# A change to a kernel

A Trainium2 kernel in raw Bass for eight cores. Each change is traced through the code before it is run; then its result is given, and at the end why.

## The inputs

From the reference program:

~~~python
kernel_name = 'mk_seq_preln_d1_jaxref_2048_0dc755'
~~~

The reference program's inputs, by name, type and shape, before any split over the cores:

~~~text
L0_attn_x: float32 [2, 4096, 2048]
L0_attn_wq: float32 [2048, 2048]
L0_attn_wk: float32 [2048, 512]
L0_attn_wv: float32 [2048, 512]
L0_attn_wo: float32 [2048, 2048]
L0_ffn_w_gate: float32 [8192, 2048]
L0_ffn_w_up: float32 [8192, 2048]
L0_ffn_w_down: float32 [2048, 8192]
~~~

## The kernel

This version passes the check below. Parts that the changes do not touch are left out, as marked.

~~~python
import numpy as np
from contextlib import ExitStack
import concourse.bass as bass
import concourse.mybir as mybir
from concourse.bass_utils import run_bass_kernel_spmd
from concourse.alu_op_type import AluOpType as OP
F32 = mybir.dt.float32
BF16 = mybir.dt.bfloat16
I32 = mybir.dt.int32
AF = mybir.ActivationFunctionType
AX = mybir.AxisListType.X
B, T, DM = 2, 4096, 2048
# ... lines 13 to 16 left out
KCH = DM // 128
# ... lines 18 to 21 left out
NTOK = 1024
NT = NTOK // 128
def build_nc():
    nc = bass.Bass("TRN2", target_bir_lowering=False)
    ctx = ExitStack()
    TE, VE, SE, SY, GP = nc.tensor, nc.vector, nc.scalar, nc.sync, nc.gpsimd
    def dram(name, shape, dt, kind):
        return nc.dram_tensor(name, shape, dt, kind=kind).ap()
    d_xq = dram("xq_rows", [NTOK, DM], F32, "ExternalInput")
    d_xkv = dram("x_kv", [T, DM], F32, "ExternalInput")
# ... lines 32 to 42 left out
    d_out = dram("out", [NTOK, DM], F32, "ExternalOutput")
    d_h = dram("h_spill", [FI // 128, 128, NTOK], F32, "Internal")
    d_rsp = dram("res_spill", [NTOK, DM], F32, "Internal")
# ... lines 46 to 49 left out
    def sem(name):
        return ctx.enter_context(nc.semaphore(name))
    def sb(stack, name, shape, dt):
        return stack.enter_context(nc.sbuf_tensor(name, shape, dt))
    def ps(stack, name, shape, dt):
        return stack.enter_context(nc.psum_tensor(name, shape, dt))
    def place(name, off, shape, dt):
        with ExitStack() as stack:
            if off:
                sb(stack, name + "_below", [128, off // 2], BF16)
            return sb(stack, name, shape, dt)
    K = 1024
    pbar = sem("pbar")
    bars = [0]
    def barrier():
        bars[0] += 5
        TE.drain().then_inc(pbar, 1)
        VE.drain().then_inc(pbar, 1)
        SE.drain().then_inc(pbar, 1)
        GP.drain().then_inc(pbar, 1)
        SY.drain().then_inc(pbar, 1)
        TE.wait_ge(pbar, bars[0])
        VE.wait_ge(pbar, bars[0])
        SE.wait_ge(pbar, bars[0])
        GP.wait_ge(pbar, bars[0])
        SY.wait_ge(pbar, bars[0])
    ident_s = sb(ctx, "ident_s", [128, 128], BF16)
    identf_s = sb(ctx, "identf_s", [128, 128], F32)
    eps_s = sb(ctx, "eps_s", [128, 1], F32)
    wacc = sb(ctx, "wacc", [128, 240], F32)
    wsml = sb(ctx, "wsml", [128, 16], F32)
# ... lines 81 to 88 stand in the diff
        SE.dma_start(out=buf[:, (a % 2) * 2048:(a % 2 + 1) * 2048],
                     in_=abs_src[a]).then_inc(abs_in[a % 2], 16)
    def abs_sum(a, buf, end):
        sl = buf[:, (a % 2) * 2048:(a % 2 + 1) * 2048]
        SE.wait_ge(abs_in[a % 2], 16 * (a // 2 + 1))
        SE.activation(sl, sl, AF.Abs, accum_out=wacc[:, a:a + 1]).then_inc(abs_done, 1)
# ... lines 95 to 101 stand in the diff
    first_group = [groups.index((ci, 0)) for ci in range(NCI)] + [NG]
    tiles_in = [[] for _ in range(NG)]
    loads_in = [[] for _ in range(NG)]
    blocks_in = [[] for _ in range(NG)]
    spread_after = {}
    for ci in range(1, NCI):
        f = first_group[ci - 1]
        at = 5 if ci == 1 else f
        spread_after[at] = ci
        for t in range(4):
            tiles_in[1 + t if ci == 1 else f - 4 + t].append(4 * ci + t)
            loads_in[at + (0, 0, 3, 4)[t]].append(4 * ci + t)
            blocks_in[at + (2, 3, 5, 6)[t]].append(4 * ci + t)
    tile_order = (7, 0, 6, 1, 5, 2, 4, 3)
    last_order = (3, 2, 1, 0, 4, 5, 6, 7)
    units = [(g, i) for g in range(KVH) for i in (tile_order if g < KVH - 1 else last_order)]
    steps = [(u, g, i, c) for u, (g, i) in enumerate(units) for c in range(i + 1)]
    NS = len(steps)
    first_step, last_step = {}, {}
    for s, (u, g, i, c) in enumerate(steps):
        first_step.setdefault(u, s)
        last_step[u] = s
    GSTEPS = NS // KVH
    LE, LT = 8, 10
    RING = 11
    passes = [(half, ob) for half in range(2) for ob in range(4)]
# ... lines 128 to 137 left out
    at_o = {n: m for m, (kind, n) in enumerate(staged) if kind == "o"}
    at_f = {n: m for m, (kind, n) in enumerate(staged) if kind == "f"}
    at_d = {n: m for m, (kind, n) in enumerate(staged) if kind == "d"}
# ... lines 141 to 146 left out
    def stages():
        stp = ExitStack()
        x_sb = place("x_sb", 0, [128, DM], F32)
# ... lines 150 to 152 left out
        x_first = place("x_first", 56 * K, [128, 4 * DM], F32)
# ... lines 154 to 193 left out
        def item_dst(i, x):
            kind, n = items[i]
            if kind == "q":
# ... lines 197 to 201 left out
        def tile_rows(j):
            return d_xq[j * 128:(j + 1) * 128, :] if j < 8 else d_xkv[(j - 8) * 128:(j - 7) * 128, :]
        def sync_p():
            def load_x(j):
                if j < 4:
                    SY.dma_start(out=x_first[:, j * DM:(j + 1) * DM],
                                 in_=tile_rows(j)).then_inc(xf_in[j], 16)
                    return
                for e in (2 * j, 2 * j + 1):
                    if e >= 10:
                        SY.wait_ge(x_free, e - 9)
                    SY.dma_start(out=x_sb[:, (e % 2) * 1024:(e % 2 + 1) * 1024],
                                 in_=tile_rows(j)[:, (e % 2) * 1024:(e % 2 + 1) * 1024]
                                 ).then_inc(x_in[e % 2], 16)
# ... lines 216 to 222 left out
            def load_w(i):
                kind, n = items[i]
                if i >= 3:
                    SY.wait_ge(w_lo, i - 2)
                src = d_wq[n % 16] if kind == "q" else (d_wk, d_wv)[n // 4][n % 4]
                SY.dma_start(out=item_src(i), in_=src).then_inc(w_in[i % 3], 16)
            def store(g):
                ci, gi = groups[g]
                SY.wait_ge(p_lo, g + 1)
                for x in range(2):
                    if ci < 2:
                        dst = d_q[x][gi, :, ci * 512:(ci + 1) * 512]
                    elif gi < 4:
# ... lines 236 to 242 left out
            load_x(0)
            load_x(1)
            SY.dma_start(out=identf_s[:, :], in_=d_identf).then_inc(s_cst, 16)
            SY.dma_start(out=ident_s[:, :], in_=d_ident).then_inc(s_cst, 16)
            load_x(2)
            load_x(3)
# ... lines 249 to 254 left out
            load_x(4)
            for g in range(NG):
# ... lines 257 to 262 left out
                if g + 1 < NG:
                    for j in tiles_in[g + 1]:
                        if j > 4:
                            load_x(j)
# ... lines 267 to 291 left out
        def tensor_p():
# ... lines 293 to 306 left out
            for g, (ci, gi) in enumerate(groups):
                if ci < 2:
                    TE.wait_ge(w_lo, item_of_q[g] + 1)
                elif g == 32:
# ... lines 311 to 348 left out
        def scalar_p():
# ... lines 350 to 364 left out
            def weight_hi(i):
                kind, n = items[i]
                SE.wait_ge(w_in[i % 3], 16 * (i // 3 + 1))
                if kind == "q" and n >= 2:
# ... lines 369 to 380 left out
            for g in range(NG):
# ... lines 382 to 387 left out
                if g == abs_first:
                    SE.wait_ge(w_lo, len(items))
                    abs_load(0, wf)
                    abs_load(1, wf)
                if abs_first < g < NG - 3 and abs_next < ABS_P:
                    abs_sum(abs_next, wf, ABS_P)
# ... lines 394 to 401 left out
                if abs_first < g < NG - 3 and g % 2 == 0 and abs_next < ABS_P:
                    abs_sum(abs_next, wf, ABS_P)
                    abs_next += 1
            assert abs_next == ABS_P
        def vector_p():
            def stats(j):
                c = 24 * (j % 2)
                for e in (2 * j, 2 * j + 1):
                    if j < 4:
                        VE.wait_ge(xf_in[j], 16)
                        x = x_first[:, j * DM:(j + 1) * DM]
# ... lines 413 to 478 left out
                ci = n // 4
                if n in (2, 3):
                    GP.wait_ge(tf_in[n - 2], 16)
                else:
                    GP.wait_ge(t_in[n % 2], 16 * (n // 2 if n >= 4 else 1))
                if n % 4 == 0 or n == 2:
                    GP.wait_ge(m_copied, ci + 1)
                x = by_token(block_src(n))
                GP.tensor_tensor(x, x, mean_b[:, :].unsqueeze(1).to_broadcast([128, 4, 512]),
                                 op=OP.subtract).then_inc(y_sub, 1)
        stp.close()
        st = ExitStack()
        kb = [[place(f"kb{x}{i}", o * K, [128, T], BF16) for i, o in enumerate(oo)]
              for x, oo in (("h", (0, 40)), ("l", (8, 48)))]
        qb = [place(f"qb{x}", o * K, [128, 3 * 512], BF16) for x, o in (("h", 16), ("l", 19))]
        mask_s = place("mask_s", 22 * K, [128, CH], BF16)
        cm = place("cm", 23 * K, [128, 16 * 4], F32)
        nb = place("nb", 23 * K + 256, [128, 2 * 4], F32)
        dn = place("dn", 23 * K + 288, [128, 2 * 32], F32)
        ds = place("ds", 23 * K + 544, [128, 4], F32)
        rd = place("rd", 23 * K + 576, [128, 2 * 4], F32)
        vb = [[place(f"vb{x}{i}", o * K, [128, T], BF16) for i, o in enumerate(oo)]
              for x, oo in (("h", (24, 168)), ("l", (32, 176)))]
        s_ring = place("s_ring", 56 * K, [128, RING * 2048], F32)
        of = place("of", 144 * K, [128, 512], F32)
        rbs = place("rbs", 146 * K, [128, 512], F32)
# ... lines 505 to 517 stand in the diff
        a_t, a_hi, a_lo, a_v = sem("a_t"), sem("a_hi"), sem("a_lo"), sem("a_v")
        s_rd, s_r, s_rb, s_of = sem("s_rd"), sem("s_r"), sem("s_rb"), sem("s_of")
# ... lines 520 to 527 stand in the diff
        def load_k(g):
            if g >= 2:
                SY.wait_ge(s_done, 4 * GSTEPS * (g - 1))
            for x in range(2):
                SY.dma_start(out=kb[x][g % 2][:, :], in_=d_k[x][g]).then_inc(k_in[g % 2], 16)
        def load_v(g, lo, hi):
            if g >= 2:
                SY.wait_ge(a_v, 4 * GSTEPS * (g - 1))
            for x in range(2):
                SY.dma_start(out=vb[x][g % 2][:, lo * 128:hi * 128].rearrange("p (k c) -> p k c", c=128),
                             in_=d_v[x][g][:, lo:hi, :]).then_inc(v_in[g % 2], 16)
        def load_q(u):
            g, i = units[u]
            if u >= 3:
                SY.wait_ge(s_done, 4 * (last_step[u - 3] + 1))
            for x in range(2):
                SY.dma_start(out=qb[x][:, (u % 3) * 512:(u % 3 + 1) * 512].rearrange(
                                 "p (h c) -> p h c", h=4),
                             in_=d_q[x][4 * g:4 * g + 4, :, i * 128:(i + 1) * 128].rearrange(
                                 "h p c -> p h c")).then_inc(q_in[u % 3], 16)
        def store_o(u):
            g, i = units[u]
            SY.wait_ge(s_ol, u + 1)
# ... lines 551 to 572 stand in the diff
                    if n == last_step[u] + LT + 3:
                        store_o(u)
                for g in range(2, KVH):
                    if n == GSTEPS * (g - 1) + LT + 2:
# ... lines 577 to 594 stand in the diff
                e = 4 * s + r
                if r == 0 and c == 0:
                    TE.wait_ge(q_in[u % 3], 32 * (u // 3 + 1))
                    if s % GSTEPS == 0:
                        TE.wait_ge(k_in[g % 2], 32 * (g // 2 + 1))
                if e >= 3:
                    TE.wait_ge(s_cp, e - 2)
                qc = slice((u % 3) * 512 + r * 128, (u % 3) * 512 + (r + 1) * 128)
                kc = slice(c * 512, (c + 1) * 512)
                kh, kl = kb[0][g % 2][:, kc], kb[1][g % 2][:, kc]
                out = sp[e % 3][:, :]
                if c == i:
                    TE.matmul(out, ident_s[:, :], mask_s[:, :], start=True, stop=False)
                TE.matmul(out, qb[0][:, qc], kh, start=(c < i), stop=False)
                TE.matmul(out, qb[0][:, qc], kl, start=False, stop=False)
                TE.matmul(out, qb[1][:, qc], kh, start=False, stop=True).then_inc(s_done, 1)
            def turn(s, r):
                e = 4 * s + r
                if e == 0:
                    TE.wait_ge(p_lo, NG)
                if r == 0:
                    TE.wait_ge(s_x, 4 * (s + 1))
                if e >= 2:
                    TE.wait_ge(a_lo, e - 1)
                for h in range(4):
                    o = (s % RING) * 2048 + h * 512 + r * 128
                    t = TE.transpose(tp[e % 2][:, h * 128:(h + 1) * 128], s_ring[:, o:o + 128],
                                     identf_s[:, :])
                t.then_inc(a_t, 1)
# ... lines 624 to 654 left out
            for n in range(END):
                for r in range(4):
                    if n < NS:
                        scores(n, r)
                    if 0 <= n - LT < NS:
                        turn(n - LT, r)
                    e = 4 * (n - LT) + r - 2
                    if 0 <= e < 4 * NS:
                        values(e)
                if NS + 2 <= n < NS + 10:
                    project(n - NS - 2)
        def vector_a():
            def take(s, r):
# ... lines 668 to 671 left out
                VE.wait_ge(s_done, e + 1)
                if s >= RING and r == 0:
                    VE.wait_ge(a_t, 4 * (s - RING + 1))
                if c > 0:
                    VE.wait_ge(s_cp, e - 3)
                prev = (cm[:, ((s - 1) % 16) * 4 + r:((s - 1) % 16) * 4 + r + 1] if c > 0 else NEG)
                VE.tensor_scalar(ring(s, r), sp[e % 3][:, :], 1.0, prev, op0=OP.mult,
                                 op1=OP.max, accum_out=acc).then_inc(s_cp, 1)
            def p_low(e):
                c = slice((e % 4) * 512, (e % 4 + 1) * 512)
                VE.wait_ge(a_hi, e + 1)
                VE.tensor_tensor(pt[1][:, c], tp[e % 2][:, :], pt[0][:, c],
                                 op=OP.subtract).then_inc(a_lo, 1)
            def denom(u):
                n = units[u][1] + 1
                VE.wait_ge(s_x, 4 * (last_step[u] + 1))
                o = (u % 2) * 32
                VE.reduce_sum(ds[:, :], dn[:, o:o + 4 * n].rearrange("p (c h) -> p h c", h=4),
                              axis=AX)
                VE.drain()
                if u >= 2:
                    VE.wait_ge(s_r, u - 1)
                VE.reciprocal(rd[:, (u % 2) * 4:(u % 2 + 1) * 4], ds[:, :]).then_inc(s_rd, 1)
            def scale_o(u):
                VE.wait_ge(s_rb, u + 1)
                if u >= 1:
# ... lines 698 to 708 stand in the diff
                        denom(u)
                for r in range(4):
                    if n < NS:
# ... lines 712 to 720 stand in the diff
                if n in (NS + 1, NS + 4, NS + 7):
                    second((n - NS) // 3)
        def scalar_a():
            def expo(s, r):
                u, g, i, c = steps[s]
                SE.wait_ge(s_nb, u + 1)
                k = (u % 2) * 32 + c * 4 + r
                SE.activation(ring(s, r), ring(s, r), AF.Exp,
                              bias=nb[:, (u % 2) * 4 + r:(u % 2) * 4 + r + 1], scale=SCALE,
                              accum_out=dn[:, k:k + 1]).then_inc(s_x, 1)
            def p_high(e):
                SE.wait_ge(a_t, e + 1)
                if e >= 4:
                    SE.wait_ge(a_v, e - 3)
                SE.copy(pt[0][:, (e % 4) * 512:(e % 4 + 1) * 512],
                        tp[e % 2][:, :]).then_inc(a_hi, 1)
            def r_copy(u):
                SE.wait_ge(s_r, u + 1)
                if u >= 1:
                    SE.wait_ge(s_of, u)
                SE.copy(rbs[:, :], rp[:, :]).then_inc(s_rb, 1)
            def o_high(u):
                SE.wait_ge(s_of, u + 1)
                if u >= 2:
                    SE.wait_ge(st_o[u % 2], 32 * (u // 2))
                SE.copy(ob[0][:, (u % 2) * 512:(u % 2 + 1) * 512], of[:, :]).then_inc(s_oh, 1)
            a = ABS_P
            SE.wait_ge(abs_done, ABS_P)
            abs_load(a, ab)
            abs_load(a + 1, ab)
            for n in range(END):
                for r in range(4):
                    if 0 <= n - LE < NS:
                        expo(n - LE, r)
                    if 0 <= n - LT < NS:
                        p_high(4 * (n - LT) + r)
                    for u in range(len(units)):
                        if r == 2 and n == last_step[u] + LT + 1:
                            r_copy(u)
                        if r == 0 and n == last_step[u] + LT + 2:
# ... lines 761 to 767 stand in the diff
        def gpsimd_a():
            for n in range(END):
                for u in range(len(units)):
                    if n == last_step[u]:
                        s = last_step[u]
                        GP.wait_ge(s_cp, 4 * (s + 1))
                        if u >= 2:
                            GP.wait_ge(s_x, 4 * (last_step[u - 2] + 1))
                        GP.tensor_scalar(nb[:, (u % 2) * 4:(u % 2 + 1) * 4],
                                         cm[:, (s % 16) * 4:(s % 16 + 1) * 4], -SCALE, None,
                                         op0=OP.mult).then_inc(s_nb, 1)
                    if n == last_step[u] + LT + 2:
                        GP.wait_ge(s_oh, u + 1)
                        c = slice((u % 2) * 512, (u % 2 + 1) * 512)
                        GP.tensor_tensor(ob[1][:, c], of[:, :], ob[0][:, c],
                                         op=OP.subtract).then_inc(s_ol, 1)
        st.close()
        stf = ExitStack()
        wf0, wf1, wf2 = [place(f"wf_{i}", o * K, [128, 2048], F32) for i, o in enumerate((152, 160, 192))]
        sg3 = place("sg3", 144 * K, [128, 2 * 2048], BF16)
        xqt0 = place("xqt0", 128 * K, [128, KCH * 512], BF16)
        xqr = place("xqr", 120 * K, [128, 2 * 2048], BF16)
        xsg = place("xsg", 16 * K, [128, NTOK], F32)
        fbn6 = place("f_bn6", 204 * K, [128, 8 * 24], F32)
        sm = place("f_sm", 204 * K + 768, [128, 160], F32)
        asum = place("asum", 204 * K + 1408, [128, 8], F32)
        onef = place("onef", 204 * K + 1440, [128, 128], F32)
        x1 = [place(f"x1_{i}", o * K, [128, 4 * DM], F32) for i, o in enumerate((56, 88))]
# ... lines 796 to 801 stand in the diff
        xqt1 = place("xqt1", 40 * K, [128, KCH * 512], BF16)
        wf34 = place("wf34", 168 * K, [128, 2 * 2048], F32)
        h_abs = place("h_abs", 88 * K, [128, 2 * 512], F32)
        ad = place("ad", 92 * K, [128, 2 * 2048], F32)
        tg = place("tg", 184 * K, [128, 3 * 512], F32)
        hb = [place(f"hb{i}", o * K, [128, 512], F32) for i, o in enumerate((190, 200, 202))]
        hmx = place("hmx", 20 * K, [128, NTOK], F32)
        hf = place("hf", 0, [128, 4 * NTOK], F32)
        hfi = place("hfi", 0, [128, 4 * NTOK], I32)
        ro = place("ro", 0, [128, 8 * 512], F32)
        hx = place("hx", 128 * K, [128, 4 * NTOK], F32)
        hxi = place("hxi", 128 * K, [128, 4 * NTOK], I32)
        rrb = place("rrb", 88 * K, [128, NTOK], F32)
        wd = place("wd", 92 * K, [128, 6 * 2048], BF16)
        hq = [place(f"hq{o}", o * K, [128, n * NTOK], BF16)
              for o, n in ((56, 16), (116, 2), (24, 8), (40, 8), (168, 8), (184, 4), (200, 2), (20, 2),
                           (128, 8), (120, 4), (16, 2))]
        hq_at = [(t, k * NTOK) for t, n in zip(hq, (16, 2, 8, 8, 8, 4, 2, 2, 8, 4, 2)) for k in range(n)]
        wq_t, xqt = [wq0, wq1], [xqt0, xqt1]
        alias = ExitStack()
        tr = [ps(alias, f"ftr{i}", [128, 1024], BF16) for i in range(2)]
        alias.close()
        alias = ExitStack()
        ps(alias, "scp_below", [128, 512], F32)
        scp = ps(alias, "scp", [128, 4], F32)
        alias.close()
# ... lines 828 to 831 left out
        s_cols, s_tot, s_wsc = sem("scale_cols"), sem("scale_tot"), sem("scale_ready")
        ot_in = [sem("ot_in0"), sem("ot_in1")]
        r_in = [sem("r_in0"), sem("r_in1")]
# ... lines 835 to 858 left out
            return wf34[:, (s - 3) * 2048:(s - 2) * 2048]
        def o_rows(x, i):
            if i < 4:
                return osb0[x][:, i * 2048:(i + 1) * 2048]
            return osb1[x][i - 4][:, :]
        def g_bank(u):
            return bank[(2, 4, 0)[u % 3]][:, :]
        def u_bank(u):
            return bank[(3, 5, 1)[u % 3]][:, :]
        def x1_block(i, ob):
            c = (i % 4) * DM + ob * 512
            return x1[i // 4][:, c:c + 512]
        def load(m):
            kind, n = staged[m]
            if before_in_slot[m] is not None:
                SY.wait_ge(it_done, before_in_slot[m] + 1)
            if 48 <= m < 50:
                SY.wait_ge(o_mm, 128)
            if kind == "o":
                src = d_wo[n % 16]
            elif kind == "d":
                src = d_wd[n]
            else:
                src = (d_wg, d_wu)[n // 4 % 2][n // 8 * 4 + n % 4]
            SY.dma_start(out=slot_ap(m), in_=src).then_inc(it_in[slot_of[m]], 16)
        def load_o(i):
# ... lines 885 to 894 stand in the diff
                    i = half * 4 + t
                    SY.wait_ge(s_x1, 4 * p + t + 1)
                    SY.dma_start(out=d_rsp[i * 128:(i + 1) * 128, ob * 512:(ob + 1) * 512],
                                 in_=x1_block(i, ob)).then_inc(st_r[half], 16)
            def store_h(u):
                oc, half, it = units_f[u]
# ... lines 901 to 919 stand in the diff
            store_x1(7)
            load(48)
            load(49)
            for u in range(NU):
                if u >= 1:
                    store_h(u - 1)
                if u >= 8 and 42 + u < at_d[6]:
                    load(42 + u)
            store_h(NU - 1)
        def project(part):
            n, t = divmod(part, 4)
            p, g = divmod(n, 4)
            half, ob = passes[p]
            if t == 0:
                if n % 16 == 0:
                    TE.wait_ge(ot_in[half], 128)
                TE.wait_ge(it_done, at_o[n] + 1)
            if n == 0 and t == 0:
                TE.wait_ge(s_cp, 4 * NS)
            if n == 0 and t == 3:
                TE.wait_ge(s_of, len(units) - 1)
            if n == 4 and t == 0:
                TE.wait_ge(s_of, len(units))
                TE.wait_ge(s_rb, len(units))
            if g == 0 and 4 * p + t >= 6:
                TE.wait_ge(s_x1, 4 * p + t - 5)
# ... lines 946 to 955 left out
        def tensor_f():
# ... lines 957 to 968 left out
            def spread(half):
                TE.wait_ge(s_xg, half + 1)
                TE.wait_ge(s_ev, 8 * half + 7)
                for t in range(4):
                    x = TE.transpose(trf[0][:, t * 128:(t + 1) * 128],
                                     s_gate[:, 4 * half + t:4 * half + t + 1].to_broadcast([128, 128]),
                                     identf_s[:, :])
                x.then_inc(s_xt, 1)
            def gate_up(u):
                oc, half, it = units_f[u]
                if u in (0, 4):
                    TE.wait_ge(s_ev, 8 * (half + 1))
                if u < 3:
                    TE.wait_ge(s_x1, (28, 30, 32)[u])
                xt = xqt[half]
                for wi, out in ((0, g_bank(u)), (1, u_bank(u))):
                    if half == 0 and it == 0:
                        TE.wait_ge(it_done, at_f[8 * oc + 4 * wi + 3] + 1)
                    if u >= 3:
                        TE.wait_ge((s_tg, s_h)[wi], u - 2)
                    w = wq_t[oc % 2][wi]
                    for k in range(KCH):
                        t = TE.matmul(out, w[:, k * 512 + it * 128:k * 512 + (it + 1) * 128],
                                      xt[:, k * 512:(k + 1) * 512], start=(k == 0),
                                      stop=(k == KCH - 1))
                    t.then_inc((s_g, s_u)[wi], 1)
# ... lines 995 to 1001 stand in the diff
                if 20 <= n < 24:
                    turn(n - 20)
                if n == 23:
                    spread(0)
            for u in range(NU):
                gate_up(u)
                if u == 2:
                    turn(4)
                    turn(5)
                if u == 3:
                    turn(6)
                    turn(7)
                    spread(1)
                if u == 112:
                    TE.wait_ge(s_cols, 2)
                    TE.matmul(scp[:, :], onef[:, :], asum[:, 4:8], start=True,
                              stop=True).then_inc(s_tot, 1)
            TE.wait_ge(s_hm, NU)
            TE.wait_ge(s_xb, 2)
            for t in range(8):
                x = TE.transpose(trf[t // 4][:, (t % 4) * 128:(t % 4 + 1) * 128],
                                 hmx[:, t * 128:(t + 1) * 128], identf_s[:, :])
            x.then_inc(s_ht, 1)
        def first(m):
            kind, n = staged[m]
            SE.wait_ge(it_in[slot_of[m]], 16 * fills[m])
            if kind == "o":
                if n == 0:
                    SE.wait_ge(s_done, 4 * NS)
# ... lines 1031 to 1034 left out
            else:
                e = n if kind == "f" else 128 + n
# ... lines 1037 to 1044 left out
                half = wsml[:, 4 + n // 4 % 2:5 + n // 4 % 2] if kind == "f" else wsml[:, 6:7]
                SE.activation(sg3[:, (e % 2) * 2048:(e % 2 + 1) * 2048], slot_ap(m), AF.Sign,
                              bias=half, scale=1.0).then_inc(it_act, 1)
        def scalar_f():
            def root(half):
                SE.wait_ge(s_var, half + 1)
                SE.activation(s_std8[:, 4 * half:4 * half + 4], mean8[:, 4 * half:4 * half + 4, 1],
                              AF.Sqrt, bias=eps_s[:, 0:1], scale=1.0).then_inc(s_std, 1)
            def evict(i):
                if i == 4:
                    SE.wait_ge(o_mm, 128)
                for a in range(2):
                    SE.wait_ge(s_t, 2 * i + a + 1)
                    dst = xqt[i // 4][:, a * 4096:(a + 1) * 4096].rearrange("p (k c) -> p k c", k=8)
                    SE.copy(dst[:, :, (i % 4) * 128:(i % 4 + 1) * 128],
                            tr[a][:, :].rearrange("p (k c) -> p k c", k=8)).then_inc(s_ev, 1)
            def spread(half):
                SE.wait_ge(s_xt, half + 1)
                SE.copy(xsg[:, half * 512:(half + 1) * 512], trf[0][:, :]).then_inc(s_xb, 1)
            def silu(u):
                SE.wait_ge(s_tg, u + 1)
                c = slice((u % 3) * 512, (u % 3 + 1) * 512)
                SE.activation(tg[:, c], tg[:, c], AF.Silu).then_inc(s_sg, 1)
            def absolute(u):
                SE.wait_ge(s_h, u + 1)
                if u >= 2:
                    SE.wait_ge(s_hm, u - 1)
                SE.activation(h_abs[:, (u % 2) * 512:(u % 2 + 1) * 512],
                              hb[u % 3][:, :], AF.Abs).then_inc(s_ab, 1)
# ... lines 1074 to 1079 stand in the diff
                    evict(n - 5)
                if kind == "f" and n == 8:
                    spread(0)
            root(1)
            for u in range(NU):
                silu(u)
                if u == 1:
                    evict(4)
                    evict(5)
                if u == 2:
                    evict(6)
                    evict(7)
                    spread(1)
                if u >= 7 and 41 + u < at_d[6]:
                    first(41 + u)
# ... lines 1095 to 1105 stand in the diff
                        load_h(ic)
                if u == 127:
                    SE.wait_ge(s_u, 124)
                    for ic in range(4, 8):
                        load_h(ic)
        def second(m):
            kind, n = staged[m]
            VE.wait_ge(it_act, m + 1)
            if kind == "o":
                c = slice((n % 2) * 2048, (n % 2 + 1) * 2048)
                VE.tensor_tensor(wo[1][:, c], slot_ap(m), wo[0][:, c],
                                 op=OP.subtract).then_inc(it_done, 1)
            elif kind == "d":
                if n >= 6:
                    VE.wait_ge(s_mm, 8 * (n - 5))
                VE.scalar_tensor_tensor(wd[:, (n % 6) * 2048:(n % 6 + 1) * 2048], slot_ap(m),
                                        wsml[:, 6:7], sg3[:, (n % 2) * 2048:(n % 2 + 1) * 2048],
                                        op0=OP.is_gt, op1=OP.min).then_inc(it_done, 1)
            else:
                oc, wi, kq = n // 8, n // 4 % 2, n % 4
                if n == 0:
                    VE.wait_ge(o_mm, 64)
                if n == 8:
                    VE.wait_ge(st_r[0], 256)
                if oc >= 2 and n % 8 == 0:
                    VE.wait_ge(s_u, 8 * (oc - 1))
                VE.scalar_tensor_tensor(wq_t[oc % 2][wi][:, kq * 2048:(kq + 1) * 2048],
                                        slot_ap(m), wsml[:, 4 + wi:5 + wi],
                                        sg3[:, (n % 2) * 2048:(n % 2 + 1) * 2048],
                                        op0=OP.is_gt, op1=OP.min).then_inc(it_done, 1)
        def scale_cols(k):
# ... lines 1137 to 1149 stand in the diff
            half = (slice(4, 6), slice(6, 7))[k]
            VE.wait_ge(s_tot, k + 1)
            VE.tensor_scalar(wsml[:, c], scp[:, c], float(2.0 ** -24), EPS, op0=OP.mult, op1=OP.add)
            VE.drain()
            VE.tensor_scalar(wsml[:, half], wsml[:, c], 0.5, None, op0=OP.mult).then_inc(s_wsc, 1)
            VE.drain()
        def vector_f():
            def add(p):
                half, ob = passes[p]
                if ob == 0:
                    VE.wait_ge(r_in[half], 64)
                for t in range(4):
                    i = half * 4 + t
                    VE.wait_ge(o_mm, 16 * p + 12 + t + 1)
                    VE.tensor_tensor(x1_block(i, ob), bank[(4 * p + t) % 6][:, :], x1_block(i, ob),
                                     op=OP.add).then_inc(s_x1, 1)
                for t in range(4):
                    i = half * 4 + t
                    VE.wait_ge(s_x1, 4 * p + t + 1)
                    VE.bn_stats(fbn6[:, 24 * i + 6 * ob:24 * i + 6 * (ob + 1)], x1_block(i, ob))
                    VE.tensor_reduce(mx[:, 4 * i + ob:4 * i + ob + 1], x1_block(i, ob), axis=AX,
                                     op=OP.max)
                    VE.tensor_reduce(mn[:, 4 * i + ob:4 * i + ob + 1], x1_block(i, ob), axis=AX,
                                     op=OP.min)
            def scales(half):
                h4 = slice(4 * half, 4 * half + 4)
# ... lines 1176 to 1181 left out
                VE.tensor_reduce(s_amax[:, h4], mx[:, h16].rearrange("p (t c) -> p t c", c=4),
                                 axis=AX, op=OP.max)
                VE.tensor_reduce(s_amin[:, h4], mn[:, h16].rearrange("p (t c) -> p t c", c=4),
                                 axis=AX, op=OP.min)
# ... lines 1186 to 1205 left out
            def quantise(i):
                x = x1[i // 4][:, (i % 4) * DM:(i % 4 + 1) * DM]
# ... lines 1208 to 1213 left out
                    VE.wait_ge(s_t, 2 * (i - 1))
                VE.tensor_scalar(xqr[:, (i % 2) * 2048:(i % 2 + 1) * 2048], x, MAGIC, MAGIC,
                                 op0=OP.add, op1=OP.subtract).then_inc(s_row, 1)
            def gate(u):
                half = units_f[u][1]
                VE.wait_ge(s_g, u + 1)
                if u in (0, 4):
                    VE.wait_ge(s_xb, half + 1)
                VE.tensor_tensor(tg[:, (u % 3) * 512:(u % 3 + 1) * 512], g_bank(u),
                                 xsg[:, half * 512:(half + 1) * 512],
                                 op=OP.mult).then_inc(s_tg, 1)
            def hidden(u):
                c = slice((u % 3) * 512, (u % 3 + 1) * 512)
                VE.wait_ge(s_u, u + 1)
                VE.wait_ge(s_sg, u + 1)
                if u >= 3:
                    VE.wait_ge(st_h[u % 3], 16 * (u // 3))
                    VE.wait_ge(s_ab, u - 2)
                VE.tensor_tensor(hb[u % 3][:, :], u_bank(u), tg[:, c], op=OP.mult).then_inc(s_h, 1)
            def largest(u):
                half = units_f[u][1]
                hm = hmx[:, half * 512:(half + 1) * 512]
                VE.wait_ge(s_ab, u + 1)
                if u == 0:
                    VE.wait_ge(s_z, 1)
                else:
# ... lines 1240 to 1253 stand in the diff
                    quantise(0)
                    quantise(1)
                if kind == "f" and n in (5, 6):
                    quantise(n - 3)
            add(7)
            scales(1)
            quantise(4)
            quantise(5)
            for u in range(NU):
                gate(u)
                if u < 2:
                    quantise(6 + u)
                if u >= 8 and 40 + u < at_d[6]:
                    second(40 + u)
                hidden(u)
                if u >= 1:
                    largest(u - 1)
                if u == 111:
                    scale_cols(1)
                if u == 114:
                    scale_read(1)
            largest(NU - 1)
            VE.wait_ge(s_ht, 1)
            for a in range(2):
                VE.tensor_reduce(hm8[:, 4 * a:4 * a + 4],
                                 trf[a][:, :].rearrange("p (t c) -> p t c", c=128), axis=AX,
# ... lines 1280 to 1315 left out
        def sync_down():
# ... lines 1317 to 1331 left out
            for d in range(6, ND):
# ... lines 1333 to 1335 left out
                load(at_d[d])
# ... lines 1337 to 1368 left out
        def scalar_down():
# ... lines 1370 to 1372 left out
            for n in range(ND - 5):
                if n >= 1:
                    first(at_d[n + 5])
                if n < 16:
                    for ic in range(4 * n, 4 * n + 4):
# ... lines 1378 to 1381 left out
                        elif 48 <= ic < 60:
# ... lines 1383 to 1432 left out
def make_in_maps(L0_attn_x, L0_attn_wq, L0_attn_wk, L0_attn_wv, L0_attn_wo,
# ... lines 1434 to 1441 left out
    wq = blocks(L0_attn_wq, DM, 128)
# ... lines 1443 to 1464 left out
def assemble_out(results):
    out = np.empty((B, T, DM), dtype=np.float32)
# ... lines 1467 to 1475 left out
~~~

## The check

Each version is built for the chip and then run in the instruction-level simulator with its race detector on. The run must end, and the outputs must be finite and agree with the reference within bounds. A version can fail by a data race, a semaphore race, a deadlock, NaN or inf, wrong values, a read of memory that it has not written, or a refusal by the build. The simulator fills memory that was never written with NaN and refuses most reads of bytes that still belong to an earlier tile. The race detector takes semaphore waits and drains, with what follows from them, as order. Queue order serves between TensorE's matmuls and transposes, except in the row-tile case below; on another engine it does not order a compute instruction's write after an earlier compute instruction's read, whatever the distance. It also counts as data races, when nothing orders them, two engines on one PSUM bank and 32-partition quadrant, reads included; two matmuls from different row tiles of one tiling mode into one bank and quadrant; and two Pool instructions in which different Q7 cores both read or both write the same 16 partitions, the cores being counted from each operand's start partition. A wait on an engine's compute instruction covers its earlier compute instructions. Most reads of SBUF or PSUM bytes last written under another tensor's name are refused, padding included.

## Change 1, to the kernel above

~~~diff
--- before.py
+++ after.py
@@ -81,8 +81,7 @@
     fin = sb(ctx, "fin", [128, 16], F32)
     s_cst, s_eps = sem("cst"), sem("eps")
     abs_src = [d[i] for d in (d_wg, d_wu, d_wd) for i in range(64)]
-    ABS_N = 176
-    ABS_V = 2 * (len(abs_src) - ABS_N)
+    ABS_N = len(abs_src)
     abs_in = [sem("abs_in0"), sem("abs_in1")]
     abs_done = sem("abs_done")
     def abs_load(a, buf):
@@ -95,7 +94,7 @@
         if a + 2 < end:
             SE.wait_ge(abs_done, a + 1)
             abs_load(a + 2, buf)
-    ABS_P, ABS_A = 89, 128
+    ABS_P, ABS_A, ABS_O = 89, 120, 128
     NCI = 10
     groups = [(ci, gi) for ci in range(NCI) for gi in range(16 if ci < 2 else 8)]
     NG = len(groups)
@@ -505,13 +504,10 @@
         ob = [place(f"ob{x}", o * K, [128, 2 * 512], BF16) for x, o in (("h", 148), ("l", 150))]
         ab = place("ab2", 152 * K, [128, 2 * 2048], F32)
         pt = [place(f"pt{x}", o * K, [128, 4 * 512], BF16) for x, o in (("h", 184), ("l", 188))]
-        av = place("av", 192 * K, [128, 3 * 1024], F32)
         tp = [ps(st, f"tp{i}", [128, 512], F32) for i in range(2)]
         op = [ps(st, f"op{i}", [128, 512], F32) for i in range(2)]
         sp = [ps(st, f"sp{i}", [128, 512], F32) for i in range(3)]
         rp = ps(st, "rp", [128, 512], F32)
-        av_in = [sem(f"av_in{i}") for i in range(3)]
-        av_done = sem("av_done")
         k_in, v_in = [sem("k_in0"), sem("k_in1")], [sem("v_in0"), sem("v_in1")]
         q_in = [sem(f"q_in{i}") for i in range(3)]
         s_done, s_cp, s_nb, s_x = sem("s_done"), sem("s_cp"), sem("s_nb"), sem("s_x")
@@ -520,8 +516,6 @@
         s_oh, s_ol = sem("s_oh"), sem("s_ol")
         st_o = [sem("st_o0"), sem("st_o1")]
         END = NS + LT + 3
-        def half_tile(h):
-            return av[:, (h % 3) * 1024:(h % 3 + 1) * 1024]
         def ring(s, r):
             o = (s % RING) * 2048 + r * 512
             return s_ring[:, o:o + 512]
@@ -551,22 +545,10 @@
             for x in range(2):
                 SY.dma_start(out=d_o[x][i, g], in_=ob[x][:, (u % 2) * 512:(u % 2 + 1) * 512]
                              ).then_inc(st_o[u % 2], 16)
-        def load_half(h):
-            if h >= 3:
-                SY.wait_ge(av_done, h - 2)
-            SY.dma_start(out=half_tile(h),
-                         in_=abs_src[ABS_N + h // 2][:, (h % 2) * 1024:(h % 2 + 1) * 1024]
-                         ).then_inc(av_in[h % 3], 16)
         def sync_a():
             for g in range(2):
                 load_v(g, 28, 32)
-            for h in range(3):
-                load_half(h)
-            next_half = 3
             for n in range(END + 1):
-                if n >= 13 and n % 2 == 1 and next_half < ABS_V:
-                    load_half(next_half)
-                    next_half += 1
                 for u in range(len(units)):
                     if u >= 3 and n == last_step[u - 3] + 1:
                         load_q(u)
@@ -577,18 +559,22 @@
                         load_k(g)
                         load_v(g, 0, 32)
                 if n == NS - 14:
+                    load(2)
+                if n == NS - 11:
                     SY.wait_ge(abs_done, ABS_A)
                     load(0)
                     load(1)
-                    SY.wait_ge(av_done, ABS_V)
-                    load(2)
-                if n == NS - 11:
                     SY.wait_ge(a_v, 4 * GSTEPS * (KVH - 1))
                     SY.wait_ge(st_o[0], 32 * 14)
                     SY.wait_ge(st_o[1], 32 * 14)
                     for i in range(4):
                         load_o(i)
-            assert next_half == ABS_V
+                for i in range(1, 8):
+                    if n == RING * (NS // RING) + i + LT + 1:
+                        SY.wait_ge(a_t, 4 * (RING * (NS // RING) + i + 1))
+                        load_x(i)
+                if n in (NS + 2, NS + 5, NS + 8):
+                    load(3 + (n - NS - 2) // 3)
         def tensor_a():
             def scores(s, r):
                 u, g, i, c = steps[s]
@@ -698,11 +684,6 @@
                     VE.wait_ge(s_ol, u)
                 VE.tensor_tensor(of[:, :], op[u % 2][:, :], rbs[:, :],
                                  op=OP.mult).then_inc(s_of, 1)
-            def sum_half(h):
-                VE.wait_ge(av_in[h % 3], 16 * (h // 3 + 1))
-                VE.reduce_sum(wacc[:, ABS_N + h:ABS_N + h + 1], half_tile(h), axis=AX,
-                              apply_absolute_value=True).then_inc(av_done, 1)
-            h = 0
             for n in range(END):
                 for u in range(len(units)):
                     if n == last_step[u] + LE + 1:
@@ -712,9 +693,6 @@
                         take(n, r)
                     if 0 <= n - LT < NS:
                         p_low(4 * (n - LT) + r)
-                    if r == 1 and n >= 12 and n % 2 == 0 and h < ABS_V:
-                        sum_half(h)
-                        h += 1
                 for u in range(len(units)):
                     if n == last_step[u] + LT + 1:
                         scale_o(u)
@@ -761,7 +739,7 @@
                             o_high(u)
                 if n in (NS, NS + 3, NS + 6):
                     first((n - NS) // 3)
-                if n >= 12 and n % 3 == 0 and a < ABS_A:
+                if n >= 12 and n % 4 == 0 and a < ABS_A:
                     abs_sum(a, ab, ABS_A)
                     a += 1
             assert a == ABS_A
@@ -796,6 +774,7 @@
         osb0 = [place(f"osb{x}0", o * K, [128, 4 * 2048], BF16) for x, o in (("h", 0), ("l", 24))]
         osb1 = [[place(f"osb{x}1{t}", o * K, [128, 2048], BF16) for t, o in enumerate(oo)]
                 for x, oo in (("h", (168, 172, 176, 180)), ("l", (184, 188, 200, 20)))]
+        ao = place("ao", 128 * K, [128, 2 * 2048], F32)
         wo = [place(f"wo{x}", o * K, [128, 2 * 2048], BF16) for x, o in (("h", 40), ("l", 48))]
         wq0 = [place(f"w{x}q0", o * K, [128, KCH * 512], BF16) for x, o in (("g", 0), ("u", 24))]
         wq1 = [place(f"w{x}q1", o * K, [128, KCH * 512], BF16) for x, o in (("g", 56), ("u", 72))]
@@ -885,10 +864,10 @@
             for x in range(2):
                 SY.dma_start(out=o_rows(x, i).rearrange("p (g c) -> p g c", g=KVH),
                              in_=d_o[x][i].rearrange("g p c -> p g c")).then_inc(ot_in[i // 4], 16)
+        def load_x(i):
+            SY.dma_start(out=x1[i // 4][:, (i % 4) * DM:(i % 4 + 1) * DM],
+                         in_=d_xq[i * 128:(i + 1) * 128, :]).then_inc(r_in[i // 4], 16)
         def sync_f():
-            def load_x(i):
-                SY.dma_start(out=x1[i // 4][:, (i % 4) * DM:(i % 4 + 1) * DM],
-                             in_=d_xq[i * 128:(i + 1) * 128, :]).then_inc(r_in[i // 4], 16)
             def store_x1(p):
                 half, ob = passes[p]
                 for t in range(4):
@@ -901,19 +880,15 @@
                 SY.wait_ge(s_h, u + 1)
                 SY.dma_start(out=d_h[oc * 4 + it, :, half * 512:(half + 1) * 512],
                              in_=hb[u % 3][:, :]).then_inc(st_h[u % 3], 16)
-            for m in range(3, 48):
+            SY.wait_ge(a_t, 4 * NS)
+            load_x(0)
+            for m in range(6, 48):
                 load(m)
-                if m == 3:
-                    SY.wait_ge(a_t, 4 * NS)
                 if m == 7:
                     SY.wait_ge(st_o[0], 32 * 16)
                     SY.wait_ge(st_o[1], 32 * 16)
-                if m < 7:
-                    load_x(m - 3)
-                elif m < 11:
+                if 7 <= m < 11:
                     load_o(m - 3)
-                elif m < 15:
-                    load_x(m - 7)
                 for p in range(1, 8):
                     if m == at_o[4 * p + 1] + 4:
                         store_x1(p - 1)
@@ -995,7 +970,7 @@
             for n in range(2, 32):
                 for t in range(4):
                     project(4 * n + t)
-                if n == 3:
+                if n == 13:
                     TE.wait_ge(s_cols, 1)
                     TE.matmul(scp[:, :], onef[:, :], asum[:, 0:4], start=True,
                               stop=True).then_inc(s_tot, 1)
@@ -1074,6 +1049,12 @@
             for m in range(3, 48):
                 first(m)
                 kind, n = staged[m]
+                if m == 4:
+                    SE.wait_ge(a_t, 4 * NS)
+                    abs_load(ABS_A, ao)
+                    abs_load(ABS_A + 1, ao)
+                if kind == "o" and 6 <= n < 6 + ABS_O - ABS_A:
+                    abs_sum(ABS_A + n - 6, ao, ABS_O)
                 if kind == "f" and n == 2:
                     root(0)
                 if kind == "f" and 5 <= n < 9:
@@ -1095,11 +1076,11 @@
                 absolute(u)
                 if u == 8:
                     SE.wait_ge(s_row, 8)
-                    SE.wait_ge(abs_done, ABS_A)
-                    abs_load(ABS_A, ad)
-                    abs_load(ABS_A + 1, ad)
-                if 10 <= u < 106 and u % 2 == 0:
-                    abs_sum(ABS_A + (u - 10) // 2, ad, ABS_N)
+                    SE.wait_ge(abs_done, ABS_O)
+                    abs_load(ABS_O, ad)
+                    abs_load(ABS_O + 1, ad)
+                if 10 <= u < 106 and (u - 10) % 3 < 2:
+                    abs_sum(ABS_O + (u - 10) // 3 * 2 + (u - 10) % 3, ad, ABS_N)
                 if u == 124:
                     SE.wait_ge(s_u, 120)
                     for ic in range(4):
@@ -1137,13 +1118,13 @@
             if k == 0:
                 VE.memset(onef[:, :], 1.0)
                 VE.memset(asum[:, :], 0.0)
-                VE.wait_ge(abs_done, ABS_A)
+                VE.wait_ge(abs_done, ABS_O)
                 VE.drain()
                 for wi in range(2):
                     VE.reduce_sum(asum[:, wi:wi + 1], wacc[:, wi * 64:(wi + 1) * 64], axis=AX)
             else:
                 VE.wait_ge(abs_done, ABS_N)
-                VE.reduce_sum(asum[:, 6:7], wacc[:, 128:ABS_N + ABS_V], axis=AX)
+                VE.reduce_sum(asum[:, 6:7], wacc[:, 128:ABS_N], axis=AX)
             VE.drain().then_inc(s_cols, 1)
         def scale_read(k):
             c = (slice(0, 2), slice(2, 3))[k]
@@ -1240,14 +1221,15 @@
                     VE.wait_ge(s_hm, u)
                 VE.tensor_tensor(hm, hm, h_abs[:, (u % 2) * 512:(u % 2 + 1) * 512],
                                  op=OP.max).then_inc(s_hm, 1)
-            scale_cols(0)
             for m in range(3, 48):
                 second(m)
                 kind, n = staged[m]
-                if kind == "o" and n == 8:
-                    scale_read(0)
                 if kind == "o" and n % 4 == 1 and n >= 4:
                     add(n // 4 - 1)
+                if kind == "o" and n == 13:
+                    scale_cols(0)
+                if kind == "o" and n == 15:
+                    scale_read(0)
                 if kind == "o" and n == 18:
                     scales(0)
                 if kind == "f" and n == 2:
~~~

### Trace

1. Hunks, in the diff's order.
 - `ABS_N = len(abs_src)` = 192; `ABS_V` is gone; `ABS_A` 128 to 120; new `ABS_O` = 128.
 - `av`, `av_in`, `av_done`, `half_tile`, `load_half` and `sum_half` are removed. These were the VectorE sums in 192K to 204K.
 - `sync_a`: `load(2)` at n = NS-14; `load(0)`, `load(1)` at NS-11; new `load_x(1..7)` guarded by `a_t`; `load(3..5)` at NS+2, NS+5, NS+8.
 - `scalar_a`: `abs_sum` every fourth n.
 - New `ao` at 128K, [128, 4096] F32, 16 KiB.
 - `load_x` moves out of `sync_f`; `sync_f` starts with a wait on `a_t` and `load_x(0)`, then loads from m = 6.
 - `tensor_f`: the scale matmul moves from n = 3 to n = 13.
 - `scalar_f`: `ao` sums for 120..127, then `ad` sums for 128..191 in a 2-of-3 pattern.
 - `scale_cols` waits and column ranges change; `scale_cols(0)` and `scale_read(0)` move to o 13 and o 15.

2. Constants. `steps` takes `range(i + 1)` over the eight tiles 0..7, so a group has 1+2+...+8 = 36 steps. The left-out KVH follows from `o_rows(x, i).rearrange("p (g c) -> p g c", g=KVH)`: a row has 2048 columns, and one `store_o` writes 512 columns per g, so KVH = 4. The 32 units agree with `SY.wait_ge(st_o[0], 32 * 16)`, which is 16 units per parity. So NS = 4 * 36 = 144, GSTEPS = 36, and END = NS + LT + 3 = 157.

3. Counts of sums. Phase p does 89. `scalar_a` has to do 89..119, 31 sums, at n = 12, 16, ..., 132; n runs to 156, so `assert a == ABS_A` holds. `scalar_f` does o 6..13, sums 120..127. The u loop has 10 <= u < 106, 96 values, two of each three, so 64 sums: u = 10 gives 128, u = 11 gives 129, u = 13 gives 130, and u = 104 ((104-10) % 3 = 1) gives 128+62+1 = 191. These close at 192.

4. Early stage loads. `load(2)` at n = 130 goes into one of `wf_0..2` (152K, 160K, 192K), by a slot table that is left out. The old order put the `av_done` wait only before `load(2)`, so it stands in 192K, and with `av` removed no printed attention buffer covers 192K to 200K (`pt` ends at 192K). `load(0)` and `load(1)` cover `ab` at 152K to 168K; `SY.wait_ge(abs_done, ABS_A)` at n = 133 stands before them and 120 covers all the `ab` sums. Closed by that wait.

5. `load(3)`, `load(4)`, `load(5)` at n = 146, 149, 152. Could these hold SyncE for ever? Slot reuse waits `it_done`, which `second(0..2)` raises at NS+1, NS+4, NS+7 on VectorE, after `first(0..2)` on ScalarE at NS, NS+3, NS+6. Their inputs, `load(0..2)`, were already issued at 130 and 133. ScalarE's `o_high(30)` at n = 135+12 = 147 needs `st_o[0]` >= 32*15, met by the store of unit 28, issued much earlier. No cycle appears here.

6. The new residual loads. `x1[0]` and `x1[1]` cover 56K to 120K; row block i is at 56K + 8K*i, exactly ring slot i of `s_ring`. Its last user should be the last step s with s % 11 = i. Steps run 0..143. Slot 0: 143. Slot 1: 133. Slot 7: 139.

7. Now the code: `if n == RING * (NS // RING) + i + LT + 1:` and `SY.wait_ge(a_t, 4 * (RING * (NS // RING) + i + 1))`. NS // RING = 13 and RING * 13 = 143. For i = 1, n == 143 + 1 + 11 = 155 and the wait asks 4 * 145 = 580. For i = 2, n = 156 and 584; for i = 3, n = 157 and 588. For i = 4..7, n would be 158..161, beyond `range(END + 1)`, which stops at 157, so these loads are never issued. Steps 144..150 do not exist.

8. Can `a_t` reach 580? The printed increment is `t.then_inc(a_t, 1)` at the end of the attention `turn(s, r)`, once per (s, r), called under `if 0 <= n - LT < NS`: 4 * 144 = 576. The code elsewhere takes 576 as the total: `SY.wait_ge(a_t, 4 * NS)` in `sync_f`. Might a later increment help? The `turn(n - 20)` of `tensor_f` is its own function, and its consumer `evict` waits `s_t`. The printed code names `a_t` in no other increment. So SyncE's wait for 580 at n = 155 cannot be met.

9. Is the value of NS a risk here? With any NS that left NS % 11 >= 8 the formula would be right; 144 leaves 1. The unit count is pinned by `store_o`'s waits and the 512-column blocks, so 144 stands.

10. Consequences. In trip 155 the block stands after the earlier stores but before the last `store_o(31)` at n = 143 + 13 = 156, and before all of `sync_f`. `load(6)` is never issued, so ScalarE's `first(6)` waits `it_in` for ever; VectorE's `second(6)` waits on `it_act`; TensorE's `project` waits on `it_done`. No engine has a path to release SyncE.

11. `ao` at 128K to 144K lies over ring slots 9 and 10. `SE.wait_ge(a_t, 4 * NS)` before `abs_load(ABS_A, ao)` covers all transposes reading them. Later `xqt0` takes the same bytes by `evict`: it waits `s_t`, which follows `quantise`'s `s_row` on VectorE, queued behind `VE.wait_ge(abs_done, ABS_O)` in `scale_cols(0)`. That chain orders the reuse.

12. `scale_cols(0)` at o 13 on VectorE needs abs sum 127, which ScalarE does at o 13 after `first` of that item; no need runs back. TensorE waits `s_cols` after project n = 13, and `scale_read(0)` comes at o 15. By the printed lines this does not cycle, though it is not reached.

13. Weighing. The one fault found is certain on every schedule: SyncE waits for 580 on a semaphore whose supply ends at 576. Before that point, the printed new accesses (`load(0..5)`, the `ab` sums) are guarded. The missing `load_x(4..7)` would come later and is masked by the stop. The forecast is a hang.

Verdict before the run: it deadlocks (chance of passing: 3 in 100).

### Result

The version deadlocked.

~~~text
DeadlockException: Deadlock detected!
simulate(): machine quiescent with 5 timeline(s) still parked — deadlock:
  Core 0: SP is stuck at I-7669 (EventSemaphore, just before kernel.py:868): a_t (Sem148) is 576 and must be >= 580. Everything found on this core that adds to it has run; PE I-15768 (Matmult, kernel.py:607) is the last in program order.
  Core 0: PL is stuck at I-32408 (EventSemaphore, just before kernel.py:1274): o_mm (Sem174) is 18 and must be >= 128. PE I-23086 (Matmult, kernel.py:929) would add 1, but comes 12 instructions after I-23074, where PE is stuck; 109 more instructions would add to it.
  Core 0: DVE is stuck at I-30488 (EventSemaphore, just before kernel.py:1145): r_in0 (Sem165) is 0 and must be >= 64. SP I-7670 (DMACopy, kernel.py:868) would add 16, but comes 1 instruction after I-7669, where SP is stuck; 3 more instructions would add to it.
  Core 0: PE is stuck at I-23074 (EventSemaphore, just before kernel.py:927): s_x1 (Sem175) is 0 and must be >= 1. DVE I-30490 (TensorTensor, kernel.py:1145) would add 1, but comes 2 instructions after I-30488, where DVE is stuck; 31 more instructions would add to it.
  Core 0: ACT is stuck at I-29021 (EventSemaphore, just before kernel.py:1008): it_in0 (Sem167) is 32 and must be >= 48. SP I-22300 (DMACopy, kernel.py:862) would add 16, but comes 12 instructions after I-7669, where SP is stuck; 56 more instructions would add to it.
~~~

## Trying a fix

Steps 7 and 8 found it: SP's wait for 580 on `a_t`, which ends at 576, is the new guard for `load_x(1)`. Its step 144 does not exist. The repair takes each slot's last real step, 133 to 139 for slots 1 to 7, in both the trip test and the wait.

~~~diff
--- before.py
+++ after.py
@@ -571,6 +571,7 @@
                         load_o(i)
                 for i in range(1, 8):
-                    if n == RING * (NS // RING) + i + LT + 1:
-                        SY.wait_ge(a_t, 4 * (RING * (NS // RING) + i + 1))
+                    last = RING * ((NS - 1 - i) // RING) + i
+                    if n == last + LT + 1:
+                        SY.wait_ge(a_t, 4 * (last + 1))
                         load_x(i)
                 if n in (NS + 2, NS + 5, NS + 8):
~~~

For i = 1 to 7 `last` is 133 to 139, so all seven loads fall at n = 144 to 150 and wait for 536 to 560, below 576. With `load_x(0)` each `r_in` reaches 64. Each load overwrites only its own ring slot after the last transpose of it. The waits name turns of the preceding trip, so no cycle shows. The remaining risk is a fault in the later `ao` or `ad` sums, or in left-out lines, that the stop hid. Chance of passing: 87 in 100.

The patched version passed the check.

The pass confirms that no wait now passes the supply of `a_t` and that all eight residual loads arrive; the patched version was not run on a chip. The patch cures the fault: each load waits for its own slot's last transpose, and nothing of the early loading is given up. `load_x(0)` needs no mending, since its `4 * NS` is exact for slot 0. The moved `ao`, `ad` and scale hunks passed only together.

## Why change 1 failed

A wait above the sum of every increment never ends; that follows from the code and the message. Before the change `SY.wait_ge(a_t, 4 * NS)` stood ahead of all eight residual loads, a total that is always reached and covers every slot. The Trainium skill's page on debugging hangs lists unsatisfiable semaphore waits as a usual cause, so a chip would hang too (not run).

The trace in hindsight. The trace reached the real cause, and steps 7 and 8 decided it. Step 10 is false in two places. "VectorE's `second(6)` waits on `it_act`": VectorE stops earlier, in `add(0)`, on `r_in0` at 0 of 64. "TensorE's `project` waits on `it_done`": it waits for `s_x1` >= 1, the 4 * p + t = 6 case, with `o_mm` at 18. ScalarE's wait in step 10 fits `it_in0` at 32 of 48, likely `first(6)`. Step 4 leaned on the left-out slot table. The message settles NS = 144 and that no unseen line adds to `a_t`. The `load_x(4..7)` that step 7 found missing are issued in the patched version, at n = 147..150.

To carry over. When loads are moved to follow the last user of each ring slot, compute that last step per slot, whether or not the step count is a multiple of the ring, then compare every wait with the semaphore's total and every trigger with the loop's end.
